# Rebalancing the count-spreading work between ScalarE and VectorE in layers 1 and 2, pacing the far-row gathers, and narrowing the far sums of layer 0

A Trainium2 kernel in raw Bass, reviewed for correctness before it was run.

## The reference

~~~python
import numpy as np
import jax
import jax.numpy as jnp
def _softmax(x, axis=-1):
    return jax.nn.softmax(x, axis=axis)
def _gelu(x):
    return jax.nn.gelu(x, approximate=True)
def _silu(x):
    return jax.nn.silu(x)
def _sigmoid(x):
    return jax.nn.sigmoid(x)
def _layernorm(x, axis=-1, eps=1e-05):
    m = jnp.mean(x, axis=axis, keepdims=True)
    v = jnp.var(x, axis=axis, keepdims=True)
    return (x - m) / jnp.sqrt(v + eps)
def _scatter_add(tgt, idx, src, axis=0):
    return tgt.at[idx].add(src)
def _segment_sum(src, seg, n):
    return jax.ops.segment_sum(src, seg, n)
kernel_name = 'mk_gnn_resnorm_d1_gnn_r8_a9337d'
def setup_inputs(seed: int=0):
    np.random.seed(seed)
    _w = jnp.asarray
    def _rec_inputs():
        import jax
        import jax.numpy as jnp
        _gk = jax.random.key(seed)
        x = -0.000202 + 1 * jax.random.normal(jax.random.fold_in(_gk, 1), (12500, 64), jnp.float32)
        _s = jax.random.randint(jax.random.fold_in(_gk, 2), (100000,), 0, 12500, jnp.int32)
        _d = jax.random.randint(jax.random.fold_in(_gk, 3), (100000,), 0, 12500, jnp.int32)
        _loop = jnp.arange(12500, dtype=jnp.int32)
        src = jnp.concatenate([_s, _d, _loop])
        dst = jnp.concatenate([_d, _s, _loop])
        _o = jnp.argsort(dst, stable=True)
        src = src[_o]
        dst = dst[_o]
        edge_attr_16 = -5.3897e-05 + 0.999841 * jax.random.normal(jax.random.fold_in(_gk, 11), (212500, 16), jnp.float32)
        return (x, src, dst, edge_attr_16)
    x, src, dst, edge_attr_16 = _rec_inputs()
    def _L0_gnn_setup():
        import jax, jax.numpy as jnp
        import numpy as np
        N, E, D, ED, H, O = (12500, 200000, 64, 16, 64, 64)
        key = jax.random.key(seed)
        ks = jax.random.split(key, 8)
        fan_in = 2 * D + ED
        s = 1.0 / np.sqrt(fan_in)
        return {'x': jax.random.normal(ks[0], (N, D), dtype=jnp.float32), 'edge_attr': jax.random.normal(ks[1], (E, ED), dtype=jnp.float32), 'edge_index': jax.random.randint(ks[2], (2, E), 0, N, dtype=jnp.int32), 'W1': jax.random.normal(ks[3], (fan_in, H), dtype=jnp.float32) * s, 'b1': jnp.zeros((H,), dtype=jnp.float32), 'W2': jax.random.normal(ks[4], (2 * H + ED, H), dtype=jnp.float32) * s, 'b2': jnp.zeros((H,), dtype=jnp.float32), 'W3': jax.random.normal(ks[5], (2 * H + ED, O), dtype=jnp.float32) * s, 'b3': jnp.zeros((O,), dtype=jnp.float32)}
    _L0_gnn_all = _L0_gnn_setup()
    _L0_gnn_in = {k: v for k, v in _L0_gnn_all.items() if k in ('W1', 'b1', 'W2', 'b2', 'W3', 'b3')}
    del _L0_gnn_all
    return {'x': x, 'src': src, 'dst': dst, 'edge_attr_16': edge_attr_16, 'L0_gnn_W1': _L0_gnn_in['W1'], 'L0_gnn_b1': _L0_gnn_in['b1'], 'L0_gnn_W2': _L0_gnn_in['W2'], 'L0_gnn_b2': _L0_gnn_in['b2'], 'L0_gnn_W3': _L0_gnn_in['W3'], 'L0_gnn_b3': _L0_gnn_in['b3']}
def reference(x, src, dst, edge_attr_16, L0_gnn_W1, L0_gnn_b1, L0_gnn_W2, L0_gnn_b2, L0_gnn_W3, L0_gnn_b3):
    import jax
    import jax.numpy as jnp
    def _L0_gnn_ref(x, edge_attr, edge_index, W1, b1, W2, b2, W3, b3):
        import jax, jax.numpy as jnp
        import numpy as np
        N, E, D, ED, H, O = (12500, 200000, 64, 16, 64, 64)
        src = edge_index[0]
        dst = edge_index[1]
        n_nodes = x.shape[0]
        def conv(h, W, b):
            m = jnp.concatenate([h[dst], h[src], edge_attr], axis=1) @ W + b
            return jax.ops.segment_sum(m, dst, num_segments=n_nodes)
        h = jax.nn.relu(conv(x, W1, b1))
        h = jax.nn.relu(conv(h, W2, b2))
        return conv(h, W3, b3)
    edge_index = jnp.stack([src, dst])
    x = _layernorm(x + _L0_gnn_ref(x, edge_attr_16, edge_index, L0_gnn_W1, L0_gnn_b1, L0_gnn_W2, L0_gnn_b2, L0_gnn_W3, L0_gnn_b3), axis=-1)
    return x
_drawn_inputs = setup_inputs
def setup_inputs(seed=0):
    import zlib
    import numpy as np
    out = dict(_drawn_inputs(seed))
    spreads = {'L0_gnn_b1': (0.0, 0.1), 'L0_gnn_b2': (0.0, 0.577), 'L0_gnn_b3': (0.0, 0.8)}
    factors = {}
    for name, (base, spread) in spreads.items():
        noise = np.random.default_rng([zlib.crc32(name.encode()), seed]).standard_normal(out[name].shape)
        drawn = base * np.exp(spread * noise) if base else spread * noise
        out[name] = jnp.asarray(drawn.astype(out[name].dtype))
    for name, factor in factors.items():
        out[name] = (out[name] * factor).astype(out[name].dtype)
    return out
~~~

## The kernel before

This version passed the check below.

Parts that the change does not touch are left out, as marked.

~~~python
import concourse.bass as bass
from concourse import mybir
from contextlib import ExitStack
def gnn_kernel(nc, x, src, dst, edge_attr, weights, out):
    fp32 = mybir.dt.float32
    bf16 = mybir.dt.bfloat16
    fp16 = mybir.dt.float16
    fp8 = mybir.dt.float8e4
    fp32r = mybir.dt.float32r
    i32 = mybir.dt.int32
    u8 = mybir.dt.uint8
    ALU = mybir.AluOpType
    ACT = mybir.ActivationFunctionType
    X = mybir.AxisListType.X
    N, D = x.shape
    E, ED = edge_attr.shape
    P = nc.NUM_PARTITIONS
    LAYERS = len(weights)
    L = 125
    TILES = N // L
    T = 4
    B = T * L
    BATCHES = TILES // T
    W = 5
    CHUNKS = B // W
    ALL_CHUNKS = N // W
    KEYS = TILES * W
    COLS = KEYS + W
    assert TILES * L == N and CHUNKS == TILES and BATCHES * T == TILES
    FAR = 125
    DENSE = B - FAR
    NEAR = 5
    GW = DENSE // NEAR
    BUILDS = DENSE // W
    PIECES = 5
    SPAN = BATCHES // PIECES
    RUN = L // SPAN
    PIECE = BUILDS // RUN
    LISTS = PIECES * PIECE
    ACT_LISTS = 2 * PIECE
    assert PIECES * SPAN == BATCHES and RUN * SPAN == L and PIECE * RUN == BUILDS
    COLUMNS = (TILES + 1) * DENSE
    BLOCK = -(-COLUMNS // 4) * 4
    PIECE_AT = [0, 7, 14, 28, 40]
    WORDS = TILES * DENSE // 2
    FIFTHS = 5
    FIFTH = TILES // FIFTHS
    GROUP_OF = FIFTH // T
    SLOTS = 6
    ALL = LAYERS * BATCHES
    LAST = (LAYERS - 1) * BATCHES
    WIDE = DENSE + 1
    SPREAD_RING = 3
    SPLIT_OF = [0, 5, 5]
    KEPT = 3
    FAR_RING = 2
    assert FIFTHS * FIFTH == TILES and GROUP_OF * T == FIFTH
    J = 11
    FJ = 18
    ROWS = [0, 112, L]
    PER_BATCH = NEAR + 1
    GROUPS = BATCHES * PER_BATCH
    GROUP_CHUNKS = GW // W
    GROUP = P * J
    FAR_GROUP = P * FJ
    STEPS = E // P
    TABLE = -(-(STEPS + 1) // 4) * 4
    TABLE_Q = TABLE // 4
    BANK = 512
    assert TABLE_Q <= BANK and COLS <= BANK and E % P and NEAR * GROUP_CHUNKS * W == DENSE
    PARTS = 3
    EXACT = 87.0
    ROUND = 12582912.0
    EPS = 1e-5
    DMA = 16
    LOWS = 5
    KEY_RING = 7
    RING = 4
    BUILD = 5
    AROWS = 3 * ED + 1
    OWN = D + AROWS
    UNIT = 10
    UNITS = TILES // UNIT
    SUM_AFTER = [1, 3, 4, 6, 8, 9]
    FIRST_MASK_AT = 5
    NARROW_ENDS = [0, 2, 5, 7]
    RELEASES = UNITS - 1
    LEAD = FJ // 2
    FIRST_RUN = 4
    assert FJ % RELEASES == 0 and (FJ + LEAD) % RELEASES == 0
    MASK_AT = [FIRST_MASK_AT, 19, 28, 42, 54]
    FAR_MASK_AT = [9, 30, 51]
    SPLIT_AT = [1, 13, 22, 36, 45, 58]
    NODES_AT = [63, 66, 68, 70, 72]
    FAR_PIECE = FJ // len(FAR_MASK_AT)
    assert FAR_PIECE * len(FAR_MASK_AT) == FJ
    assert BUILDS % LOWS == 0 and len(SUM_AFTER) == PER_BATCH and NODES_AT[-1] < BUILDS
    S = D + ED + 1
    rows_d = [nc.dram_tensor(f"rows_{n}", (BATCHES, P, T, D), fp32).ap() for n in range(1, LAYERS)]
    feats = [x] + [nc.dram_tensor(f"feats_{n}", (N, D), fp32).ap() for n in range(1, LAYERS)]
    counts = nc.dram_tensor("counts", (BATCHES, P, WORDS), bf16).ap()
    parts_d = [nc.dram_tensor(f"parts_{n}", (N, PARTS * D), bf16).ap() for n in range(LAYERS)]
    attr_sums = nc.dram_tensor("attr_sums", (BATCHES, AROWS, B), fp32).ap()
    masks_d = nc.dram_tensor("far_masks_kept", (BATCHES, P, FJ * FAR // 2), bf16).ap()
    starts_d = nc.dram_tensor("starts", (L * LISTS,), fp32).ap()
    far_starts_d = nc.dram_tensor("far_starts", (BATCHES,), fp32).ap()
    slow_acc = nc.dram_tensor("slow_acc", (N, S), fp32).ap()
    ctx = ExitStack()
    with ctx:
        def sb(name, shape, dt=fp32):
            return ctx.enter_context(nc.sbuf_tensor(name, shape, dt))
        def sem(name):
            return ctx.enter_context(nc.semaphore(name))
        early_at = -(-nc.sbuf_base // 32) * 32
        ROOM = T * 2 * D * 4
# ... lines 116 to 124 left out
        HALF = T * 2 * D
        PART = T * PARTS * D * 2
# ... lines 127 to 160 left out
        def whole_tile(layer, t):
            b = t // T
            return (BATCHES - whole_last + b // GROUP_OF) * T + t % T if layer == LAYERS - 1 else t
        def units_of(g):
            return SPLIT_OF[g // BATCHES] if BATCHES < g < ALL else 0
        def unit_at(g, i):
            ones_before = BATCHES - 1
            if g < LAST:
                return (g - BATCHES - 1) * FIFTHS * SPLIT_OF[1] + i
            return ones_before * FIFTHS * SPLIT_OF[1] + (g - LAST) * FIFTHS * SPLIT_OF[2] + i
        def spreads_to(g, i):
            def share(n):
                return n // 2 if i % 2 else (n + 1) // 2
            first = share(FIFTHS * SPLIT_OF[1])
            if g < LAST:
                return (g - BATCHES - 1) * first + i // 2 + 1
            return (BATCHES - 1) * first + (g - LAST) * share(FIFTHS * SPLIT_OF[2]) + i // 2 + 1
        def batch_of(g, i):
            q, r = divmod(i, units_of(g))
            return q * GROUP_OF + r
        def slot_at(n):
            return [BLOCK + k * FIFTH * DENSE for k in range(SLOTS - 1)][n % SLOTS] if n % SLOTS < SLOTS - 1 else 0
        def fifth_of(g, t):
            return FIFTHS * (g - BATCHES) + t // FIFTH
        def counted(g, t, tiles=1):
            at = slot_at(fifth_of(g, t)) + t % FIFTH * DENSE
            return blocks_flat[0:L, at:at + tiles * DENSE].rearrange("p (t s) -> p t s", t=tiles)
        blocks = blocks_flat[:, :].rearrange("p (k c) -> p k c", k=2)[:, :, 0:COLUMNS].rearrange("p k (t s) -> p k t s", s=DENSE)
        block_flat_words = blocks_flat[:, :].bitcast(bf16)
        block_words = block_flat_words.rearrange("p (k c) -> p k c", k=2)
        block_codes = blocks_flat[:, :].bitcast(u8).rearrange("p (k c) -> p k c", k=2)[:, :, TILES * DENSE:COLUMNS]
        SLOT = T * PARTS * D
        second = parts_flat[:, TILES * PARTS * D:2 * TILES * PARTS * D]
# ... lines 194 to 254 left out
        ones_row = early(P, fp32, rows=1)
        sampled = far_rows[:, :, :, :].rearrange("p k j c -> p (k j c)")
        table = sampled[0:1, 0:2 * TABLE].bitcast(i32)
        table_f = sampled[0:1, 2 * TABLE:4 * TABLE].bitcast(fp32)
# ... lines 259 to 264 left out
        ps = ctx.enter_context(nc.psum_tensor("ps", [P, 8, BANK], fp32))
        build = ps[:, 0:BUILD, :]
        def acc_ps(g, at=slice(0, DENSE)):
            return ps[:, 5 if g < BATCHES or g % 2 else 0, at]
        turn_ps = ps[0:D, 6, 0:B]
        z_ps = ps[0:L, 6, 0:T * D].rearrange("p (t d) -> p t d", d=D)
        attr_ps = ps[D:OWN, 7, 0:B]
        table_ps = ps[0:L, 0:4, 0:TABLE_Q]
        deg_ps = ps[0:L, 7, BANK - T:BANK]
        flag_ps = ps[0:1, 7, 0:P + 2]
        def per_node(v):
            return v.rearrange("p (t a) -> p t a", a=1).to_broadcast([L, T, D])
        consts_ready = sem("consts_ready")
        rows_cleared = sem("rows_cleared")
        table_loaded = sem("table_loaded")
        table_ready = sem("table_ready")
        table_spread = sem("table_spread")
        table_kept = sem("table_kept")
        bases_ready = sem("bases_ready")
        halves_ready = sem("halves_ready")
# ... lines 285 to 352 left out
        bad_ready = sem("bad_ready")
        def slow_buf(at, width, dt=fp32, rows=P):
            return blocks_flat[0:rows, at * 4:(at + width) * 4].bitcast(dt)
        ZERO = TILES * S
# ... lines 357 to 365 left out
        AT = ZERO + 3 * S + 2 * P + 3
# ... lines 367 to 381 left out
        TURNS = STEPS + 1
        LEFT_OVER = E - STEPS * P
# ... lines 384 to 410 left out
        def slow_sp(sp):
# ... lines 412 to 439 left out
            sp.wait_ge(slow_stored, (LAYERS * TILES + 1) * DMA)
        def slow_pool(pool):
            for layer in range(LAYERS):
                pool.wait_ge(slow_zeroed, (layer + 1) * DMA)
                def turn(i, n, count):
                    for loaded in slow_loaded[layer]:
                        pool.wait_ge(loaded, (i + 1) * DMA)
                    pool.sem_inc(slow_seen, 1)
                    nc.gpsimd.indirect_dma_start(
                        slow_rows[0:count, 0:D], None, feats[layer],
                        bass.IndirectOffsetOnAxis(ap=slow_src[0:count, 0:1], axis=0)).then_inc(slow_gathered[layer], DMA)
                    nc.gpsimd.indirect_dma_start(
                        slow_old[0:count, :], None, slow_acc,
                        bass.IndirectOffsetOnAxis(ap=slow_dst[0:count, 0:1], axis=0)).then_inc(slow_gathered[layer], DMA)
                    pool.wait_ge(slow_new_ready, n + 1)
                    pool.sem_inc(slow_seen, 1)
                    nc.gpsimd.indirect_dma_start(
# ... lines 457 to 464 left out
        def slow_dve(dve):
# ... lines 466 to 468 left out
            for layer in range(LAYERS):
# ... lines 470 to 484 left out
                with dve.Fori(0, TILES) as t:
# ... lines 486 to 495 left out
                    if layer < LAYERS - 1:
                        nc.vector.tensor_scalar(slow_out, slow_z, 0.0, None, ALU.max).then_inc(slow_ready, 1)
                    else:
                        ordered_step(nc.vector.tensor_tensor(slow_z, slow_z, slow_x, ALU.add), 3)
# ... lines 500 to 508 left out
        def slow_pe(pe):
            for layer in range(LAYERS):
# ... lines 511 to 520 left out
                with pe.Fori(0, TILES) as t:
# ... lines 522 to 524 left out
                    nc.tensor.transpose(slow_h_ps, slow_h, ident[0:L, 0:L])
                    nc.tensor.transpose(slow_sums_ps, slow_sums, ident[0:L, 0:L]).then_inc(slow_tile_turned, 1)
                    pe.wait_ge(slow_tile_kept, n + 1)
                    nc.tensor.matmul(slow_own_ps, slow_h_t, w_own[layer][0:D, :], start=True, stop=True)
                    nc.tensor.matmul(slow_rest_ps, slow_sums_t, slow_w, start=True, stop=True).then_inc(slow_conv, 1)
        def load_h(engine, g):
            layer, b = divmod(g, BATCHES)
# ... lines 532 to 617 left out
        def _(sp):
# ... lines 619 to 633 left out
            def load_block(g, q):
# ... lines 635 to 638 left out
                if n - SLOTS >= FIFTHS:
                    used, fifth = divmod(n - SLOTS, FIFTHS)
                    sp.wait_ge(spread_used, unit_at(BATCHES + used, (fifth + 1) * GROUP_OF - 1) + 1)
                elif n >= SLOTS:
                    sp.wait_ge(block_used, n - SLOTS + 1)
# ... lines 644 to 731 left out
        def _(pool):
# ... lines 733 to 740 left out
            nc.gpsimd.memset(ident[:, :], 0.0).then_inc(consts_ready, 1)
            pool.wait_ge(consts_ready, 5)
            nc.gpsimd.affine_select(out=ident[:, :], in_=ident[:, :], compare_op=ALU.not_equal, fill=1.0,
                                    base=0, pattern=[[-1, P]], channel_multiplier=1).then_inc(consts_ready, 1)
# ... lines 745 to 750 left out
            for i in range(PIECES):
                pool.wait_ge(bases_ready, i + 1)
                for k in range(i * PIECE, (i + 1) * PIECE):
                    gather_window(dst, dst_w, k, L, dst_landed[i])
                for k in range(i * PIECE, (i + 1) * PIECE):
                    gather_window(src, src_w, k, L, src_landed[i])
            gather_window(dst, dst_w, LISTS, BATCHES, far_window_landed)
            def gather_rows(g, j):
                layer = g // BATCHES
                if j == 0:
                    if layer == 0:
                        pool.wait_ge(far_src_loaded[g % 2], (g // 2 + 1) * DMA)
                    if g % BATCHES <= 1:
                        stores = 1 if layer == 0 else BATCHES if layer < LAYERS - 1 else whole_last
                        if stores:
                            pool.wait_ge(parts_stored[layer], stores * 2 * DMA)
                        if layer == LAYERS - 1:
                            pool.wait_ge(staged_stored[0], (BATCHES - whole_last + 1) // 2 * 2 * DMA)
                            pool.wait_ge(staged_stored[1], (BATCHES - whole_last) // 2 * 2 * DMA)
                    if g >= 2:
                        pool.wait_ge(far_summed, g - 1)
                nc.gpsimd.indirect_dma_start(
                    far_rows[:, g % 2, j, 0:PARTS * D], None, parts_d[layer],
                    bass.IndirectOffsetOnAxis(ap=far_src[:, g % BATCHES, j:j + 1], axis=0)).then_inc(far_landed[g % 2], DMA)
            def gather_batch(g):
                for j in range(FJ):
                    gather_rows(g, j)
            def wait_release(g, point):
                if point == 0:
                    if g:
                        pool.wait_ge(far_summed, g)
                    return
                u = point - 1
                if u in SUM_AFTER:
                    pool.wait_ge(attr_summed, g * PER_BATCH + SUM_AFTER.index(u) + 1)
                elif g and u == 0:
                    pool.wait_ge(deg_turned, g)
                elif g and u == 2:
                    pool.wait_ge(turned, g)
                else:
                    pool.wait_ge(narrowed, g * len(NARROW_ENDS) + NARROW_ENDS.index(u) + 1)
            gathered = 0
            for g in range(BATCHES - 1):
                rows = FJ if 0 < g < BATCHES - 2 else FJ + LEAD
                for point in range(RELEASES):
                    wait_release(g, point)
                    for n in range(gathered, gathered + rows // RELEASES):
                        gather_rows(*divmod(n, FJ))
                    gathered += rows // RELEASES
            assert gathered == BATCHES * FJ
            for g in range(BATCHES, ALL):
                if g == BATCHES:
                    for n in range(2 * FJ):
                        if n and n % FIRST_RUN == 0 and n // FIRST_RUN <= FIFTHS:
                            pool.wait_ge(block_used, n // FIRST_RUN)
                        gather_rows(g + n // FJ, n % FJ)
                    continue
                if g % BATCHES == 0:
                    gather_batch(g)
                if (g + 1) % BATCHES:
                    gather_batch(g + 1)
            pool.wait_ge(bad_ready, 1)
            worse = pool.value_load(bad[0:1, 0:1], min_val=0, max_val=1)
            with pool.If(worse > 0):
                slow_pool(pool)
        @block.scalar
        def _(act):
            act.wait_ge(table_spread, 1)
            nc.scalar.copy(table_rows.rearrange("p (q c) -> p q c", q=4), table_ps).then_inc(table_kept, 1)
            act.wait_ge(table_kept, 1)
# ... lines 821 to 885 left out
                    store_counts(g + 1)
            store_attr(act, BATCHES - 1)
            scale_rows(BATCHES - 1)
            make_rows(BATCHES - 1)
            store_parts(act, BATCHES - 1)
            store_nodes(act, BATCHES - 1)
            load_h(act, BATCHES + 1)
            load_attr(act, BATCHES + 1)
            def spread_act(g, first, stop):
                for i in range(first + first % 2, min(stop, FIFTHS * units_of(g)), 2):
                    u = unit_at(g, i)
                    t = batch_of(g, i) * T
                    if i == 0 or batch_of(g, i - 2) // GROUP_OF != t // FIFTH:
                        wait_fifth(act, g, t)
                    if u >= SPREAD_RING:
                        act.wait_ge(spread_used, u - SPREAD_RING + 1)
                    else:
                        act.wait_ge(spread_cleared, 1)
                    nc.scalar.copy(spread[0:L, u % SPREAD_RING, :, 0:DENSE], counted(g, t, T)).then_inc(act_spread, 1)
            def keep_acc(g):
                act.wait_ge(far_summed, g + 1)
                act.wait_ge(conv_ready, g)
                nc.scalar.copy(acc_sb, acc_ps(g, slice(0, B))).then_inc(acc_kept, 1)
            def keep_h(g):
                act.wait_ge(turned, g + 1)
                nc.scalar.copy(own_sb[0:D, g % 2, :], turn_ps).then_inc(h_kept, 1)
            def make_std(g):
                act.wait_ge(var_ready, g - LAST + 1)
                nc.scalar.activation(std[:, :], var[:, :], ACT.Sqrt, bias=eps[0:L, 0:1],
                                     scale=1.0 / D).then_inc(std_ready, 1)
            def give_rows(g):
                if g < LAST:
                    make_rows(g)
                    store_parts(act, g)
                else:
                    make_std(g)
            def give_nodes(g):
                store_nodes(act, g)
                if LAST <= g + 2 < ALL:
                    load_x(act, g + 2)
            spread_act(BATCHES + 1, 0, 3)
            for g in range(BATCHES, ALL):
                h = g + 1
                m = units_of(h)
                if g % BATCHES == 0:
                    spread_act(h, 3, 2 * m + 2)
                    keep_acc(g)
                    keep_h(g)
                    load_h(act, g + 2)
                    spread_act(h, 2 * m + 2, FIFTHS * m)
                    spread_act(h + 1, 0, 1)
                    load_attr(act, g + 2)
                    give_rows(g)
                    give_nodes(g)
                    spread_act(h + 1, 1, 3)
                    continue
                keep_acc(g)
                spread_act(h, 3, 5)
                keep_h(g)
                if g + 2 < ALL:
                    load_h(act, g + 2)
                if h % BATCHES == 0 and h < ALL:
                    spread_act(h, 5, 7)
                    give_rows(g)
                    give_nodes(g)
                    spread_act(h, 7, 3 * m + 2)
                    load_attr(act, g + 2)
                    spread_act(h, 3 * m + 2, FIFTHS * m)
                else:
                    spread_act(h, 5, 3 * m + 2)
                    if g + 2 < ALL:
                        load_attr(act, g + 2)
                    spread_act(h, 3 * m + 2, 3 * m + 4)
                    give_rows(g)
                    spread_act(h, 3 * m + 4, FIFTHS * m)
                    give_nodes(g)
                spread_act(h + 1, 0, 3)
            act.wait_ge(bad_ready, 1)
            worse = act.value_load(bad[0:1, 0:1], min_val=0, max_val=1)
            with act.If(worse > 0):
                slow_act(act)
        @block.vector
        def _(dve):
            steps = [0]
# ... lines 970 to 1077 left out
            piece_bases(PIECES - 1)
            nc.vector.memset(far_rows[:, :, :, PARTS * D:(PARTS + 1) * D], 0.0).then_inc(zeros_ready, 1)
            def make_low(b, n):
                m = (b * BUILDS + n) // LOWS
# ... lines 1082 to 1128 left out
            def make_far_masks(b, js):
# ... lines 1130 to 1135 left out
                nc.vector.scalar_tensor_tensor(
# ... lines 1137 to 1139 left out
                    in1=from_one[:, 0:FAR].rearrange("p (a n) -> p a n", a=1).to_broadcast(shape),
                    op0=ALU.subtract, op1=ALU.is_equal, saturate=False).then_inc(far_masked, 1)
            def keep_acc(g):
                dve.wait_ge(far_summed, g + 1)
                if g:
                    dve.wait_ge(conv_ready, g)
                nc.vector.tensor_copy(acc_sb, acc_ps(g, slice(0, B))).then_inc(acc_kept, 1)
            def keep_attr(b):
                dve.wait_ge(attr_summed, (b + 1) * PER_BATCH)
# ... lines 1149 to 1185 left out
            def make_nodes(g, amid=None):
                layer, b = divmod(g, BATCHES)
                dve.wait_ge(conv_ready, g + 1)
                if g:
                    dve.wait_ge(*((parts_ready, g) if g <= LAST else (nodes_ready, g)))
                if 1 <= g <= LAST:
                    dve.wait_ge(nodes_ready, g)
                nc.vector.tensor_copy(z[:, :, :], z_ps).then_inc(conv_taken, 1)
                dve.wait_ge(conv_taken, g + 1)
                if layer < LAYERS - 1:
                    if layer + 1 == LAYERS - 1 and is_split(layer + 1, b):
# ... lines 1197 to 1199 left out
                        high, low = (halves_of(layer + 1, b)[:, :, k, :] for k in range(2))
                        ordered(nc.vector.tensor_scalar(high, z[:, :, :], 0.0, None, ALU.max))
                        nc.vector.scalar_tensor_tensor(out=low, in0=z[:, :, :], scalar=0.0, in1=high, op0=ALU.max, op1=ALU.subtract)
                        to = [staged[0:L, n % 2, :, k, :] for k in range(PARTS)]
                    else:
                        t = whole_tile(layer + 1, b * T)
                        to = [parts[0:L, (layer + 1) % 2, t:t + T, k, :] for k in range(PARTS)]
                    ordered(nc.vector.tensor_scalar(to[0], z[:, :, :], 0.0, None, ALU.max))
                    ordered(nc.vector.scalar_tensor_tensor(out=left[:, :, :], in0=z[:, :, :], scalar=0.0, in1=to[0],
                                                           op0=ALU.max, op1=ALU.subtract))
                    ordered(nc.vector.tensor_copy(to[1], left[:, :, :]))
                    nc.vector.tensor_tensor(to[2], left[:, :, :], to[1], ALU.subtract).then_inc(parts_ready, 1)
                    return
                n = g - LAST
                dve.wait_ge(x_loaded[g % 2], (n // 2 + 1) * 2 * DMA)
                ordered(nc.vector.tensor_tensor(z[:, :, :], z[:, :, :], x_rows[:, g % 2, :, :], ALU.add))
                ordered(nc.vector.tensor_reduce(mean[:, :], z[:, :, :], axis=X, op=ALU.add))
                if amid:
                    spread_dve(g + 1, amid, amid + 2)
                ordered(nc.vector.scalar_tensor_tensor(out=z[:, :, :], in0=per_node(mean[:, :]), scalar=-1.0 / D,
                                                       in1=z[:, :, :], op0=ALU.mult, op1=ALU.add))
                ordered(nc.vector.tensor_tensor(left[:, :, :], z[:, :, :], z[:, :, :], ALU.mult))
                nc.vector.tensor_reduce(var[:, :], left[:, :, :], axis=X, op=ALU.add).then_inc(var_ready, 1)
                dve.wait_ge(std_ready, n + 1)
                ordered(nc.vector.reciprocal(rstd[:, :], std[:, :]))
                dve.wait_ge(nodes_stored[g % 2], node_stores(g - 2))
                nc.vector.tensor_tensor(node_rows[0:L, g % 2, :, :], z[:, :, :], per_node(rstd[:, :]), ALU.mult
                                        ).then_inc(nodes_ready, 1)
            def find_flags():
                ordered(nc.vector.tensor_reduce(flag_rows[:, 1:2], deg[:, :], axis=X, op=ALU.add))
                nc.vector.tensor_reduce(flag_rows[:, 3:4], deg[:, :].rearrange("p (b t) -> p b t", t=T)[:, :, T - 1], axis=X, op=ALU.add)
                ordered(nc.vector.tensor_reduce(flag_rows[:, 4:5], found_of[:, :], axis=X, op=ALU.add))
                ordered(nc.vector.tensor_tensor(flag_rows[:, 5:6], flag_rows[:, 1:2], flag_rows[:, 3:4], ALU.subtract))
                nc.vector.tensor_tensor(flag_rows[:, 2:3], flag_rows[:, 5:6], flag_rows[:, 4:5], ALU.subtract)
                nc.vector.tensor_reduce(flag_rows[:, 0:1], often[:, :], axis=X, op=ALU.max).then_inc(flags_ready, 1)
            def find_bad():
                dve.wait_ge(flags_turned, 1)
                nc.vector.tensor_reduce(flags[:, 0:1], flag_ps[:, 0:L], axis=X, op=ALU.max)
                nc.vector.tensor_scalar(flags[:, 1:2], flag_ps[:, L:L + 1], float(E) - 0.5, None, ALU.is_lt)
                ordered(nc.vector.tensor_scalar(flags[:, 3:4], flag_ps[:, L + 1:L + 2], 0.5, None, ALU.is_ge))
                ordered(nc.vector.tensor_scalar(flags[:, 0:1], flags[:, 0:1], EXACT + 0.5, None, ALU.is_ge))
                ordered(nc.vector.tensor_reduce(flags[:, 4:5], flags[:, 0:4], axis=X, op=ALU.max))
                nc.vector.tensor_copy(bad[:, :], flags[:, 4:5]).then_inc(bad_ready, 1)
            for g in range(-1, BATCHES):
# ... lines 1244 to 1284 left out
                        elif n == NODES_AT[4]:
                            node_lows(g - 1)
            keep_attr(BATCHES - 1)
            keep_acc(BATCHES - 1)
            keep_deg(BATCHES - 1)
            keep_h(BATCHES - 1)
            make_nodes(BATCHES - 1)
            find_flags()
            def spread_dve(g, first, stop):
                for i in range(first + 1 - first % 2, min(stop, FIFTHS * units_of(g)), 2):
                    u = unit_at(g, i)
                    t = batch_of(g, i) * T
                    if i == 1 or batch_of(g, i - 2) // GROUP_OF != t // FIFTH:
                        wait_fifth(dve, g, t)
                    if u >= SPREAD_RING:
                        dve.wait_ge(spread_used, u - SPREAD_RING + 1)
                    else:
                        dve.wait_ge(spread_cleared, 1)
                    nc.vector.tensor_copy(spread[0:L, u % SPREAD_RING, :, 0:DENSE], counted(g, t, T)).then_inc(dve_spread, 1)
            def halve(q):
                dve.wait_ge(block_used, q + 1)
                for rows in ([4, 3], [2, 1, 0]):
                    made = [[parts[0:L, 1, (q * GROUP_OF + r) * T:(q * GROUP_OF + r + 1) * T, k, :] for k in range(PARTS)]
                            for r in rows]
                    into = [halves_of(1, q * GROUP_OF + r) for r in rows]
                    behind = len(rows) - 1
                    dve.wait_ge(dve_step, steps[0])
                    for k in range(len(rows)):
                        step(nc.vector.tensor_tensor(sums[0:L, k, :, :], made[k][0], made[k][1], ALU.add))
                    for k in range(len(rows)):
                        dve.wait_ge(dve_step, steps[0] - behind)
                        step(nc.vector.tensor_tensor(sums[0:L, k, :, :], sums[0:L, k, :, :], made[k][2], ALU.add))
                    dve.wait_ge(dve_step, steps[0])
                    for k in range(len(rows)):
                        step(nc.vector.tensor_copy(into[k][:, :, 0, :], sums[0:L, k, :, :]))
                    for k in range(len(rows)):
                        dve.wait_ge(dve_step, steps[0] - behind)
                        step(nc.vector.tensor_tensor(into[k][:, :, 1, :], sums[0:L, k, :, :], into[k][:, :, 0, :], ALU.subtract))
                dve.wait_ge(dve_step, steps[0])
                nc.vector.engine_nop().then_inc(halved, 1)
            dve.wait_ge(applied, BATCHES)
            dve.wait_ge(counts_stored[0], (BATCHES + 1) // 2 * DMA)
            nc.vector.memset(spread[:, :, :, DENSE:WIDE].bitcast(fp32), 0.0).then_inc(spread_cleared, 1)
            dve.wait_ge(parts_stored[1], BATCHES * 2 * DMA)
            for q in range(FIFTHS):
                halve(q)
            spread_dve(BATCHES + 1, 0, 2)
            for g in range(BATCHES, ALL):
                h = g + 1
                m = units_of(h)
                if g % BATCHES == 0:
                    spread_dve(h, 3, 2 * m + 2)
                    if g == BATCHES:
                        find_bad()
                    spread_dve(h, 2 * m + 2, FIFTHS * m)
                    spread_dve(h + 1, 0, 2)
                    make_nodes(g)
                    continue
                nodes_at = 7 if h % BATCHES == 0 else 3 * m + 2 + m % 2
                spread_dve(h, 3, nodes_at)
                if LAST < g and h < ALL:
                    make_nodes(g, nodes_at)
                    spread_dve(h, nodes_at + 2, FIFTHS * m)
                else:
                    make_nodes(g)
                    spread_dve(h, nodes_at, FIFTHS * m)
                spread_dve(h + 1, 0, 2)
            dve.wait_ge(bad_ready, 1)
            worse = dve.value_load(bad[0:1, 0:1], min_val=0, max_val=1)
            with dve.If(worse > 0):
                slow_dve(dve)
        @block.tensor
        def _(pe):
            pe.wait_ge(consts_ready, 6)
            pe.wait_ge(table_ready, 1)
            for q in range(4):
                last = nc.tensor.matmul(table_ps[:, q, :], ones_row[:, 0:L], table_f[:, q * TABLE_Q:(q + 1) * TABLE_Q],
                                        start=True, stop=True)
            last.then_inc(table_spread, 1)
# ... lines 1364 to 1396 left out
            def apply_wide(g, t):
# ... lines 1398 to 1403 left out
                if layer:
                    moving = counted(g, t).rearrange("p a s -> p (a s)")
                else:
                    moving = blocks[0:L, g % 2, t, :]
                nc.tensor.matmul(acc_ps(g), parts[0:L, layer % 2, whole_tile(layer, t), 0:2, :].rearrange("p k d -> p (k d)"),
                                 moving, start=alone, stop=False)
            def apply_split(g, i):
                layer = g // BATCHES
                b = batch_of(g, i)
                u = unit_at(g, i)
                if i == 0:
                    apply_start(g)
                if g == BATCHES + 1 and i % units_of(g) == 0:
                    pe.wait_ge(halved, i // units_of(g) + 1)
                pe.wait_ge(dve_spread if i % 2 else act_spread, spreads_to(g, i))
                rows = halves_of(layer, b)
                for j in range(T):
                    last = nc.tensor.matmul(acc_ps(g, slice(0, WIDE)), rows[:, j, :, :].rearrange("p k d -> p (k d)"),
                                            spread[0:L, u % SPREAD_RING, j, :], start=(i == 0 and j == 0),
                                            stop=(i == TILES // T - 1 and j == T - 1))
                last.then_inc(spread_used, 1)
            def apply_narrow(g, tiles):
                layer = g // BATCHES
                for t in tiles:
                    side = t % 2 * D
                    if layer:
                        moving = counted(g, t).rearrange("p a s -> p (a s)")
                    else:
                        moving = blocks[0:L, g % 2, t, :]
                    last = nc.tensor.matmul(acc_ps(g)[side:side + D, :], parts[0:L, layer % 2, whole_tile(layer, t), 2, :],
                                            moving, start=False, stop=(t >= TILES - 2))
                return last
            def sum_attr(b, k):
# ... lines 1437 to 1445 left out
                js = J if k < NEAR else FJ
                at = slice(k * GW, (k + 1) * GW) if k < NEAR else slice(DENSE, B)
                mask = masks[:, group % 2, :, :] if k < NEAR else far_masks[:, b % 2, :, :]
                for j in range(js):
                    last = nc.tensor.matmul(attr_ps[:, at], attr_parts[:, group % 2, j, 0:AROWS], mask[:, j, :],
                                            start=(j == 0), stop=(j == js - 1))
                last.then_inc(attr_summed, 1)
            def sum_far(g):
                at = slice(DENSE, B)
                if g < BATCHES:
                    pe.wait_ge(far_masked, far_masked_of(g))
                else:
                    pe.wait_ge(far_masks_loaded[g % 2], loads_of(g) * DMA)
                pe.wait_ge(far_landed[g % 2], (g // 2 + 1) * FJ * DMA)
                if g == 0:
                    pe.wait_ge(zeros_ready, 1)
                for j in range(FJ):
                    nc.tensor.matmul(acc_ps(g, at), far_rows[:, g % 2, j, 0:2 * D], far_masks[:, g % 2, j, :],
                                     start=(j == 0), stop=False)
                for j in range(FJ):
                    last = nc.tensor.matmul(acc_ps(g, at), far_rows[:, g % 2, j, 2 * D:4 * D],
                                            far_masks[:, g % 2, j, :], start=False, stop=(j == FJ - 1))
                last.then_inc(far_summed, 1)
            def turn_deg(b):
                pe.wait_ge(attr_kept, b + 1)
                if b:
                    pe.wait_ge(deg_kept, b)
                for t in range(T):
                    last = nc.tensor.matmul(deg_ps[:, t:t + 1], own_sb[D:OWN, b % 2, t * L:(t + 1) * L],
                                            ident[D:OWN, OWN - 1:OWN], start=True, stop=True)
                last.then_inc(deg_turned, 1)
            def turn_h(g):
# ... lines 1478 to 1482 left out
                for t in range(T):
                    last = nc.tensor.transpose(turn_ps[:, t * L:(t + 1) * L], h_rows[0:L, g % 2, t, :], ident[0:L, 0:L])
                last.then_inc(turned, 1)
            def conv(g, tiles):
# ... lines 1487 to 1590 left out
_INS = ["x", "src", "dst", "edge_attr_16", "L0_gnn_W1", "L0_gnn_b1", "L0_gnn_W2", "L0_gnn_b2",
        "L0_gnn_W3", "L0_gnn_b3"]
def kernel(**inputs):
# ... lines 1594 to 1599 left out
    for name in _INS:
        a = _np.ascontiguousarray(inputs[name])
        arrays[f"in_{name}"] = a
        aps[name] = nc.dram_tensor(f"in_{name}", a.shape, _mybir.dt.from_np(a.dtype), kind="ExternalInput").ap()
    out = nc.dram_tensor("out_0", inputs["x"].shape, _mybir.dt.float32, kind="ExternalOutput").ap()
# ... lines 1605 to 1609 left out
~~~

## The change

The change moves one more of the 25 spread units per batch to ScalarE (`ACT_TOO = 19`). VectorE's spread becomes a `tensor_tensor` max against a zero in PSUM, so that it stays out of the two-port mode that shuts GpSimd out of SBUF. Far-row gathers for the next batch are issued a few at a time, paced by `spread_used`. Halving of layer 1's parts is interleaved with the first spreads, and layer 0's far sums multiply the third part at 64 columns instead of padding it with zeros.

~~~diff
--- before.py
+++ after.py
@@ -51,8 +51,9 @@
     LAST = (LAYERS - 1) * BATCHES
     WIDE = DENSE + 1
     SPREAD_RING = 3
     SPLIT_OF = [0, 5, 5]
+    ACT_TOO = 19
     KEPT = 3
     FAR_RING = 2
     assert FIFTHS * FIFTH == TILES and GROUP_OF * T == FIFTH
     J = 11
@@ -167,15 +168,13 @@
             ones_before = BATCHES - 1
             if g < LAST:
                 return (g - BATCHES - 1) * FIFTHS * SPLIT_OF[1] + i
             return ones_before * FIFTHS * SPLIT_OF[1] + (g - LAST) * FIFTHS * SPLIT_OF[2] + i
+        def act_spreads(i):
+            return i % 2 == 0 or i == ACT_TOO
         def spreads_to(g, i):
-            def share(n):
-                return n // 2 if i % 2 else (n + 1) // 2
-            first = share(FIFTHS * SPLIT_OF[1])
-            if g < LAST:
-                return (g - BATCHES - 1) * first + i // 2 + 1
-            return (BATCHES - 1) * first + (g - LAST) * share(FIFTHS * SPLIT_OF[2]) + i // 2 + 1
+            mine = [k for k in range(FIFTHS * GROUP_OF) if act_spreads(k) == act_spreads(i)]
+            return (g - BATCHES - 1) * len(mine) + mine.index(i) + 1
         def batch_of(g, i):
             q, r = divmod(i, units_of(g))
             return q * GROUP_OF + r
         def slot_at(n):
@@ -271,8 +270,9 @@
         attr_ps = ps[D:OWN, 7, 0:B]
         table_ps = ps[0:L, 0:4, 0:TABLE_Q]
         deg_ps = ps[0:L, 7, BANK - T:BANK]
         flag_ps = ps[0:1, 7, 0:P + 2]
+        zero_ps = ps[0:L, 1, 0:1]
         def per_node(v):
             return v.rearrange("p (t a) -> p t a", a=1).to_broadcast([L, T, D])
         consts_ready = sem("consts_ready")
         rows_cleared = sem("rows_cleared")
@@ -807,9 +807,12 @@
                     continue
                 if g % BATCHES == 0:
                     gather_batch(g)
                 if (g + 1) % BATCHES:
-                    gather_batch(g + 1)
+                    for j in range(FJ):
+                        if j:
+                            pool.wait_ge(spread_used, unit_at(g, j * (FIFTHS * GROUP_OF) // FJ - 1) + 1)
+                        gather_rows(g + 1, j)
             pool.wait_ge(bad_ready, 1)
             worse = pool.value_load(bad[0:1, 0:1], min_val=0, max_val=1)
             with pool.If(worse > 0):
                 slow_pool(pool)
@@ -891,12 +894,14 @@
             store_nodes(act, BATCHES - 1)
             load_h(act, BATCHES + 1)
             load_attr(act, BATCHES + 1)
             def spread_act(g, first, stop):
-                for i in range(first + first % 2, min(stop, FIFTHS * units_of(g)), 2):
+                for i in range(first, min(stop, FIFTHS * units_of(g))):
+                    if not act_spreads(i):
+                        continue
                     u = unit_at(g, i)
                     t = batch_of(g, i) * T
-                    if i == 0 or batch_of(g, i - 2) // GROUP_OF != t // FIFTH:
+                    if i % GROUP_OF < 2:
                         wait_fifth(act, g, t)
                     if u >= SPREAD_RING:
                         act.wait_ge(spread_used, u - SPREAD_RING + 1)
                     else:
@@ -939,26 +944,26 @@
                     give_nodes(g)
                     spread_act(h + 1, 1, 3)
                     continue
                 keep_acc(g)
-                spread_act(h, 3, 5)
+                spread_act(h, 3, 7)
                 keep_h(g)
                 if g + 2 < ALL:
                     load_h(act, g + 2)
                 if h % BATCHES == 0 and h < ALL:
-                    spread_act(h, 5, 7)
                     give_rows(g)
                     give_nodes(g)
                     spread_act(h, 7, 3 * m + 2)
                     load_attr(act, g + 2)
                     spread_act(h, 3 * m + 2, FIFTHS * m)
                 else:
-                    spread_act(h, 5, 3 * m + 2)
+                    spread_act(h, 7, 3 * m + 2)
                     if g + 2 < ALL:
                         load_attr(act, g + 2)
-                    spread_act(h, 3 * m + 2, 3 * m + 4)
+                    rows_at = 3 * m + 6
+                    spread_act(h, 3 * m + 2, rows_at)
                     give_rows(g)
-                    spread_act(h, 3 * m + 4, FIFTHS * m)
+                    spread_act(h, rows_at, FIFTHS * m)
                     give_nodes(g)
                 spread_act(h + 1, 0, 3)
             act.wait_ge(bad_ready, 1)
             worse = act.value_load(bad[0:1, 0:1], min_val=0, max_val=1)
@@ -1213,14 +1218,14 @@
                 n = g - LAST
                 dve.wait_ge(x_loaded[g % 2], (n // 2 + 1) * 2 * DMA)
                 ordered(nc.vector.tensor_tensor(z[:, :, :], z[:, :, :], x_rows[:, g % 2, :, :], ALU.add))
                 ordered(nc.vector.tensor_reduce(mean[:, :], z[:, :, :], axis=X, op=ALU.add))
-                if amid:
-                    spread_dve(g + 1, amid, amid + 2)
                 ordered(nc.vector.scalar_tensor_tensor(out=z[:, :, :], in0=per_node(mean[:, :]), scalar=-1.0 / D,
                                                        in1=z[:, :, :], op0=ALU.mult, op1=ALU.add))
                 ordered(nc.vector.tensor_tensor(left[:, :, :], z[:, :, :], z[:, :, :], ALU.mult))
                 nc.vector.tensor_reduce(var[:, :], left[:, :, :], axis=X, op=ALU.add).then_inc(var_ready, 1)
+                if amid:
+                    spread_dve(g + 1, amid, amid + 4)
                 dve.wait_ge(std_ready, n + 1)
                 ordered(nc.vector.reciprocal(rstd[:, :], std[:, :]))
                 dve.wait_ge(nodes_stored[g % 2], node_stores(g - 2))
                 nc.vector.tensor_tensor(node_rows[0:L, g % 2, :, :], z[:, :, :], per_node(rstd[:, :]), ALU.mult
@@ -1290,18 +1295,22 @@
             keep_h(BATCHES - 1)
             make_nodes(BATCHES - 1)
             find_flags()
             def spread_dve(g, first, stop):
-                for i in range(first + 1 - first % 2, min(stop, FIFTHS * units_of(g)), 2):
+                for i in range(first, min(stop, FIFTHS * units_of(g))):
+                    if act_spreads(i):
+                        continue
                     u = unit_at(g, i)
                     t = batch_of(g, i) * T
-                    if i == 1 or batch_of(g, i - 2) // GROUP_OF != t // FIFTH:
+                    if i % GROUP_OF < 2:
                         wait_fifth(dve, g, t)
                     if u >= SPREAD_RING:
                         dve.wait_ge(spread_used, u - SPREAD_RING + 1)
                     else:
                         dve.wait_ge(spread_cleared, 1)
-                    nc.vector.tensor_copy(spread[0:L, u % SPREAD_RING, :, 0:DENSE], counted(g, t, T)).then_inc(dve_spread, 1)
+                    nc.vector.tensor_tensor(spread[0:L, u % SPREAD_RING, :, 0:DENSE], counted(g, t, T),
+                                            zero_ps.rearrange("p (t s) -> p t s", t=1).to_broadcast([L, T, DENSE]), ALU.max
+                                            ).then_inc(dve_spread, 1)
             def halve(q):
                 dve.wait_ge(block_used, q + 1)
                 for rows in ([4, 3], [2, 1, 0]):
                     made = [[parts[0:L, 1, (q * GROUP_OF + r) * T:(q * GROUP_OF + r + 1) * T, k, :] for k in range(PARTS)]
@@ -1323,29 +1332,32 @@
                 dve.wait_ge(dve_step, steps[0])
                 nc.vector.engine_nop().then_inc(halved, 1)
             dve.wait_ge(applied, BATCHES)
             dve.wait_ge(counts_stored[0], (BATCHES + 1) // 2 * DMA)
-            nc.vector.memset(spread[:, :, :, DENSE:WIDE].bitcast(fp32), 0.0).then_inc(spread_cleared, 1)
+            nc.vector.memset(spread[:, :, :, DENSE:WIDE].bitcast(fp32), 0.0)
+            ordered(nc.vector.memset(zero_ps, 0.0))
+            nc.vector.engine_nop().then_inc(spread_cleared, 1)
             dve.wait_ge(parts_stored[1], BATCHES * 2 * DMA)
+            first = units_of(BATCHES + 1)
             for q in range(FIFTHS):
                 halve(q)
-            spread_dve(BATCHES + 1, 0, 2)
+                spread_dve(BATCHES + 1, q * first, (q + 1) * first)
             for g in range(BATCHES, ALL):
                 h = g + 1
                 m = units_of(h)
                 if g % BATCHES == 0:
-                    spread_dve(h, 3, 2 * m + 2)
                     if g == BATCHES:
                         find_bad()
-                    spread_dve(h, 2 * m + 2, FIFTHS * m)
+                    else:
+                        spread_dve(h, 3, FIFTHS * m)
                     spread_dve(h + 1, 0, 2)
                     make_nodes(g)
                     continue
                 nodes_at = 7 if h % BATCHES == 0 else 3 * m + 2 + m % 2
                 spread_dve(h, 3, nodes_at)
                 if LAST < g and h < ALL:
                     make_nodes(g, nodes_at)
-                    spread_dve(h, nodes_at + 2, FIFTHS * m)
+                    spread_dve(h, nodes_at + 4, FIFTHS * m)
                 else:
                     make_nodes(g)
                     spread_dve(h, nodes_at, FIFTHS * m)
                 spread_dve(h + 1, 0, 2)
@@ -1414,9 +1426,9 @@
                 if i == 0:
                     apply_start(g)
                 if g == BATCHES + 1 and i % units_of(g) == 0:
                     pe.wait_ge(halved, i // units_of(g) + 1)
-                pe.wait_ge(dve_spread if i % 2 else act_spread, spreads_to(g, i))
+                pe.wait_ge(act_spread if act_spreads(i) else dve_spread, spreads_to(g, i))
                 rows = halves_of(layer, b)
                 for j in range(T):
                     last = nc.tensor.matmul(acc_ps(g, slice(0, WIDE)), rows[:, j, :, :].rearrange("p k d -> p (k d)"),
                                             spread[0:L, u % SPREAD_RING, j, :], start=(i == 0 and j == 0),
@@ -1456,16 +1468,21 @@
                     pe.wait_ge(far_masked, far_masked_of(g))
                 else:
                     pe.wait_ge(far_masks_loaded[g % 2], loads_of(g) * DMA)
                 pe.wait_ge(far_landed[g % 2], (g // 2 + 1) * FJ * DMA)
-                if g == 0:
+                if g == BATCHES:
                     pe.wait_ge(zeros_ready, 1)
                 for j in range(FJ):
                     nc.tensor.matmul(acc_ps(g, at), far_rows[:, g % 2, j, 0:2 * D], far_masks[:, g % 2, j, :],
                                      start=(j == 0), stop=False)
                 for j in range(FJ):
-                    last = nc.tensor.matmul(acc_ps(g, at), far_rows[:, g % 2, j, 2 * D:4 * D],
-                                            far_masks[:, g % 2, j, :], start=False, stop=(j == FJ - 1))
+                    if g < BATCHES:
+                        side = j % 2 * D
+                        last = nc.tensor.matmul(acc_ps(g, at)[side:side + D, :], far_rows[:, g % 2, j, 2 * D:3 * D],
+                                                far_masks[:, g % 2, j, :], start=False, stop=(j >= FJ - 2))
+                    else:
+                        last = nc.tensor.matmul(acc_ps(g, at), far_rows[:, g % 2, j, 2 * D:4 * D],
+                                                far_masks[:, g % 2, j, :], start=False, stop=(j == FJ - 1))
                 last.then_inc(far_summed, 1)
             def turn_deg(b):
                 pe.wait_ge(attr_kept, b + 1)
                 if b:
~~~

## The check

The check is the build for the chip, then a run in the instruction-level simulator with its race detector on. The run must end, and the outputs must be finite and agree with the reference within bounds. The ways it can end:

A. it passes
B. a data race: two accesses to the same memory (SBUF, PSUM or DRAM) that nothing orders, a PSUM bank conflict among them
C. a semaphore race: a wait that different increments can meet, or an increment or clear that is not ordered with a wait and can change what the wait sees
D. deadlock or hang: instructions wait on each other for ever, whether the build finds the cycle, the simulator stops, or the run times out
E. NaN or inf turns up in an output or on the way
F. wrong values: finite, but they differ from the reference by more than the check allows
G. a read of memory that was never written or still holds another tile's data, or an access out of bounds
H. the build refuses the kernel: no space, an operand or instruction that the hardware rules do not allow, or a check of the builder such as low-precision accumulation
I. the chip stops the program with an error

## The review, before the run

**Unit bookkeeping.** Each batch g ≥ 26 has 25 units. ScalarE owns the 13 even ones plus 19, so 14; VectorE owns 11.
- `unit_at` equals (g−26)·25+i on both of its branches, so `spreads_to` with `(g - BATCHES - 1) * len(mine)` is right.
- ScalarE in a regular batch: 0,2 | 4,6 | 8..16 | 18,19,20 | 22,24.
- ScalarE at h=50: 0,2 | 4,6 | 8..16 | 18,19,20,22,24.
- VectorE in a regular batch: 1 | 3..17 | 21,23, with 21 inside `make_nodes` when `amid` is set (18 to 21).
- VectorE at h=26: 1,3 / 5,7,9 / 11,13 / 15,17 / 21,23.
- No unit is lost, doubled or out of order. PE picks the semaphore with the same `act_spreads(i)`.

**Block waits.** `i % GROUP_OF < 2` fires for VectorE at 1,5,11,15,21 and for ScalarE at 0,6,10,16,20. That is the first unit each engine takes of each fifth. Safe.

**Spread ring.** Every write still waits for `spread_used` ≥ u−2. The three consecutive ScalarE units 18, 19, 20 need units 15, 16, 17 used; VectorE's 21 needs 18. Safe.

**zero_ps.** It lies in bank 1. Visible users of that bank are `table_ps` and `build`, both finished once `applied` reaches 25. The accumulators use banks 5 and 0; `turn_ps`/`z_ps` use 6; `attr_ps`, `deg_ps` and `flag_ps` use 7. In the code shown, only VectorE touches bank 1 afterwards.
- The memset is `ordered` before `spread_cleared` is raised. The earlier spread memset completes before it in the same queue, a pattern `find_flags` already relies on.
- The instruction has one SBUF and one PSUM tensor input, within the one-PSUM-input limit on the Trainium skill's PSUM page.
- Mixed input dtypes are already used in `halve`. Counts are nonnegative, so max with 0 returns them unchanged.

**Interleaved halving.** Unit 3 of batch 26 waits for unit 0, which needs `halved` ≥ 1, already raised. Unit 17 waits for unit 14, which needs `halved` ≥ 3, while `halve(3)` is already done. Unit 21 waits for unit 18, with `halved` at 5. No cycle. The zero column of `spread` was already cleared before halving in the old order, so `sums` should not overlap it.

**Paced gathers.** j=1 waits for unit 0 and j=17 for unit 22 of batch g, while the rows are for g+1. For the sums of batch g, `keep_acc` waits for `far_summed` alone before it reads all 500 columns, so `sum_far(g)` must close batch g; the gathers of g+1 therefore gate nothing inside g. `far_rows` reuse is still guarded by `far_summed` at j=0. At g=50, `gather_batch(50)` comes first.

**Layer 0 far sums.** Third parts alternate between partitions 0–63 and 64–127 and close at j=16 and j=17, as `apply_narrow` does. The two halves are added later, so the sum is unchanged. The zero padding is first read at g=25, which is where `zeros_ready` is now awaited.

**Standard deviation path.** `var_ready` now precedes the amid spread. ScalarE issues 18 to 20 before `make_std`, and its unit 24 needs VectorE's 21, which comes before the wait on `std_ready`. No cycle.

**Least trusted place.** `spread_act(h, 3, 7)` now precedes `keep_h(g)`. Unit 6 needs unit 3 of h used, where unit 4 needed only unit 1. If PE waited for `h_kept` in `conv(g)` before issuing unit 3, ScalarE and PE would block each other.

In regular batches the conv sits near unit 15: VectorE stops at 17, the most the ring allows before it. At h=50 both engines stopped at 7 in the old code, which by the same rule puts the conv at about unit 4 or 5, after unit 3. The margin is thin and the PE loop is not shown.

Chances: A 76%, B 4%, C 2%, D 10%, E 1%, F 3%, G 1%, H 2%, I 1%.

Forecast: A.

## The result

The version passed the check. It also gave the right result on a Trainium2 chip.

## Which parts matter

Each of these was run through the same check:

- the change without its part at lines 1223 to 1303 (from `dve.wait_ge(std_ready, n + 1)`) of the kernel before: failed with a data race ("RaceCondition: Single-core race (core 0) / WRITE(spread_51) without proper synchronization with prior op WRITE(spread_51) which is DVE instruction #3532, but this WRITE is only synchronized with DVE instructions through #3530. / Prior Instruction I-24342 : DVE TensorCopy wait:S[spread_used]>=17 out=[dt.float32r@spread_51_set+1504:[[4512, 125], [376, 4], [1, 375]]] in=[dt.float8e4@blocks_set+58876:[[75752, 125], [1, 1500]]]  update:S[dve_spread]++1")
- the change without its part at lines 1327 to 1347 (from `nc.vector.memset(spread[:, :, :, DENSE:WIDE].bitcast(fp32), 0.0).then_`) of the kernel before: failed with a data race ("RaceCondition: Single-core race (core 0) / WRITE(spread_51) without proper synchronization with prior op READ(spread_51) which is PE instruction #14218, but this WRITE is only synchronized with PE instructions through #14209. / Prior Instruction I-46388 :  PE Matmult wait:S[dve_spread]>=296 out=[dt.float32@ps_set:[[4096, 128], [1, 376]]] in=[dt.float32r@spread_51_set+3008:[[4512, 125], [1, 376]], dt.float32r@halves_last_49_set+10752:[[12800, 125], [1, 128]]] start_tensor_calc=False stop_tensor_calc=False tile_size=(128, 128) tile_position=(0, 0) ")
- the change without its part at lines 1418 to 1467 (from `pe.wait_ge(dve_spread if i % 2 else act_spread, spreads_to(g, i))`) of the kernel before: deadlocked ("DeadlockException: Deadlock detected! / simulate(): machine quiescent with 22 timeline(s) still parked — deadlock: /   core 0 I-14359: parked on SemWait { wait: SyncWait { sync_type: semaphore, id: 181, ant_name: Some("spread_used"), wait_mode: sem_ge_imm, wait_value: Some(20), wait_reg: None }, receive_overhead_ns: 8 }")

## Why

**Ownership of each unit.** Per batch from 26 on, `act_spreads` gives ScalarE the thirteen even units and 19. VectorE gets 1, 3, …, 17, 21 and 23, which is eleven. Both producers, `spreads_to` and the PE wait use that one function. Two of the runs with a part left out show what happens when they disagree.

Without the part at 1223 to 1303, VectorE's loop still takes every odd unit, so both engines produce 19. The reported prior write waits for `spread_used` ≥ 17 at offset 1504. That is u = 19 and slot 19 % 3 = 1, so it is VectorE's copy of unit 19 of batch 26. The later write is not named; it could be ScalarE's unit 19 or its 22, which uses the same slot.

Without the part at 1418 to 1467, PE waits for unit 19 of batch 26 on `dve_spread`, but with ScalarE's ordinal: 19 is the eleventh entry of its list. In code order:
- PE has consumed units 0 to 18 and stands at unit 19, needing `dve_spread` ≥ 11.
- VectorE has issued 1 to 17 and 21, ten in all. It stands at 23, needing `spread_used` ≥ 21.

Each waits for the other. The printed waiter needs 20, which ScalarE's unit 22, Pool's row j = 15 and the load of block 14 all ask for, so the line does not say which one it is.

**The split of VectorE's units around `make_nodes`.** `spread_dve(g + 1, amid, amid + 4)` with amid = 18 emits only unit 21, and `spread_dve(h, nodes_at + 4, FIFTHS * m)` then emits 23. Without the part at 1327 to 1347 the second call starts at `nodes_at + 2` = 20 and emits 21 again. The report fits exactly: 296 = 26·11 + 10 is the tenth VectorE unit of batch 52, which is 21. Its u is 671, slot 2, offset 3008. Batch 52 is the first spread with `amid` set. The ring wait, `spread_used` ≥ 669, was already met, so nothing held the second write back from PE's read of the first.

**Ring.** With one producer per unit, the wait `u - SPREAD_RING + 1` orders every overwrite after PE's use. It guards reuse of a slot and does not detect a unit written twice.

**Standard deviation.** VectorE raises `var_ready`, emits 21, then waits for `std_ready`. ScalarE emits 18, 19 and 20 before `make_std`. Unit 21 needs only units up to 18 used, so neither blocks the other.

**`zero_ps`.** It is in bank 1, while the accumulators use banks 5 and 0 and the other late PSUM views shown use 6 and 7. It is cleared after `applied` reaches 25, and in the code shown only VectorE reads it afterwards. The second run also dropped this clearing, but it stopped on the race at batch 52, before any output was compared, so what a stale value there does to the outputs is not shown.

**Far sums and gathers.** For g < 25 `sum_far` reads no column of `far_rows` past 3D, so `zeros_ready` is first needed at g = 25, where PE now waits. Pool's last paced wait, j = 17, asks for unit 22 of batch g, while the rows belong to g + 1. Neither part was left out by itself: the third run also restored the old far sums and stopped on the deadlock. No run isolates them; beyond the code they rest on the whole version's pass and its chip run.

## On a chip

The simulator pass does not show whether replacing the copy by a max against PSUM actually keeps VectorE off the port pair it shares with GpSimd; the Trainium skill's VectorE page says `tensor_tensor` has no two-port mode, but no timing is shown. The stated chip run gave the right result, so correctness is not in question for the inputs it was run on.

## The review in hindsight

The forecast was right. What decided it was listing each engine's units call by call and concluding "No unit is lost, doubled or out of order", together with "PE picks the semaphore with the same `act_spreads(i)`". All three runs with a part left out break one of those two statements: unit 19 produced twice, unit 21 produced twice, and PE waiting on the wrong engine's semaphore.

The review gave its least trust to `spread_act(h, 3, 7)` ahead of `keep_h(g)`, estimating where `conv` sits from where the engines stop. The pass closes that, but the estimate did not.

One real gap: it did not discuss `find_bad`, which moved from the middle of batch 26's spreads to after all of them. The diff shows that `flag_ps` in bank 7 is therefore read later. It should have asked what may write that bank meanwhile, or noted that this could not be settled. The passing run settles it.

## What to carry to other kernels

When units of work move between two producer engines, write out every call's index range for each engine and check that each unit appears once, in order, on the engine whose semaphore the consumer waits for. A ring-slot wait protects reuse but not a unit produced twice: both doubled units here came out as data races. A consumer that takes its count from one engine's list and its semaphore from the other waits for the wrong work: here it deadlocked once the ring left no slack, and where the count is met early it could read a slot too soon.
